# A change to a kernel

A Trainium2 kernel in raw Bass. Each change is traced through the code before it is run; then its result is given, and at the end why.

## The inputs

From the reference program:

~~~python
kernel_name = 'mk_flamingo_gated_d2_seqx_r8_9461d8'
~~~

The reference program's inputs, by name, type and shape:

~~~text
x: float32 [32, 64, 128]
ctx_1024: float32 [32, 64, 128]
g_xattn: float32 [2]
g_ffn: float32 [2]
L0_xattn_gamma_x: float32 [128]
L0_xattn_beta_x: float32 [128]
L0_xattn_gamma_l: float32 [128]
L0_xattn_beta_l: float32 [128]
L0_xattn_Wq: float32 [128, 512]
L0_xattn_Wkv: float32 [128, 1024]
L0_xattn_Wo: float32 [512, 128]
L0_ffn_W_r: float32 [128, 128]
L0_ffn_W_k: float32 [128, 128]
L0_ffn_W_v: float32 [128, 128]
L0_ffn_mu_r: float32 [128]
L0_ffn_mu_k: float32 [128]
L1_ffn_router_w: float32 [8, 128]
L1_ffn_w1: float32 [8, 512, 128]
L1_ffn_b1: float32 [8, 512]
L1_ffn_w2: float32 [8, 128, 512]
L1_ffn_b2: float32 [8, 128]
~~~

## The kernel

This version passes the check below. Parts that the changes do not touch are left out, as marked.

~~~python
from contextlib import ExitStack
import numpy as np
import concourse.bass as bass
from concourse import mybir
FP32, FP16, BF16, I32 = mybir.dt.float32, mybir.dt.float16, mybir.dt.bfloat16, mybir.dt.int32
ALU, ACT, AXL = mybir.AluOpType, mybir.ActivationFunctionType, mybir.AxisListType
B, T, D = 32, 64, 128
TB = 2
NT = B // TB
EPS = 1e-5
H0, HD0 = 8, 64
NP = H0 // 2
INNER = H0 * HD0
H1, HD1 = 16, 8
E, F = 8, 512
FC = F // 128
REG = B * T + 128
NULL = E * REG
TOK = B * T
SLOTS = 40
ROW = D + 2
# ... lines 22 to 27 stand in the diff
        self.eng, self.sem, self.base, self.n = eng, sem, 0, 0
    def at(self, base):
        self.base, self.n = base, 0
# ... lines 31 to 38 stand in the diff
    with eng.Fori(1, last // 2) as i:
        body(2 * i, 0)
        body(2 * i + 1, 1)
def slots(eng, body):
    for j in range(4):
        body(j, j)
    with eng.Fori(1, SLOTS // 4 - 1) as i:
        for j in range(4):
            body(4 * i + j, j)
    for j in range(4):
        body(SLOTS - 4 + j, j)
def turns_and_routes(eng, turn, routes):
    turn(0, 0)
    turn(1, 1)
    with eng.Fori(1, 4) as i:
        turn(2 * i, 0)
        turn(2 * i + 1, 1)
    for t in range(8, NT):
        if t - 1 in routes:
            routes[t - 1]()
        turn(t, t % 2)
def after(k, n):
    return not isinstance(k, int) or k >= n
def program(nc, a, out):
    ctx = ExitStack()
    with ctx:
        def sb(name, shape, dt=FP32):
            return ctx.enter_context(nc.sbuf_tensor(name, shape, dt))
        def sem(name):
# ... lines 68 to 109 left out
        def sb0(name, shape, dt=FP32):
            return early.enter_context(nc.sbuf_tensor(name, shape, dt))
# ... lines 112 to 115 left out
        wo_sb = sb0("wo_sb", [128, NP, D])
# ... lines 117 to 120 left out
        wk_s = sb0("wk_s", [128, 2, INNER], FP16)
        wkr_s = sb0("wkr_s", [128, 2, INNER], FP16)
        wvT = sb0("wvT", [128, NP, D])
        wvo = sb0("wvo", [128, H0, D])
        stat = sb0("stat", [128, B, 6])
        mv = sb0("mv", [128, B, 2])
        nwt = sb0("nwt", [128, 6, B])
        scale_j = sb0("scale_j", [128, B])
        bias_j = sb0("bias_j", [128, B])
        xn = sb0("xn", [128, 2, TB, D])
        x_s = sb0("x_s", [128, 2, 2, TB, D], FP16)
        xT = sb0("xT", [128, 2, 2, TB, 128], FP16)
        kT = sb0("kT", [128, 2, NP, TB, 128])
        kT_b = sb0("kT_b", [128, 2, NP, TB, 128], BF16)
        qT = sb0("qT", [128, 2, NP, TB, 2, T])
        qT_b = sb0("qT_b", [128, 2, NP, TB, 2, T], BF16)
        kcos = sb0("kcos", [128, 2, NP, TB, T])
        ksin = sb0("ksin", [128, 2, NP, TB, T])
        nmax = sb0("nmax", [128, 2, TB, NP], BF16)
# ... lines 140 to 145 stand in the diff
        early = ExitStack()
        zT = sb0("zT", [128, 2, GT * TB, T + 1])
        mixed = sb0("mixed", [128, 2, 2, GT * TB, T])
        act_k = sb0("act_k", [128, 2, GT * D])
        recept = sb0("recept", [128, 2, GT * D])
        k1_s = sb0("k1_s", [128, 2, NT * D], FP16)
        v1_s = sb0("v1_s", [128, 2, NT * D], FP16)
        qr = sb0("qr", [128, 2, 2, D])
        q_st = sb0("q_st", [128, 2, H1, 4, 8], FP16)
        k_st = sb0("k_st", [128, 2, H1, 4, 8], FP16)
        v_bd = sb0("v_bd", [128, 2, 2, H1 // 2, TB, 17], FP16)
        qT1 = sb0("qT1", [128, 2, 4, 128], FP16)
        qT2 = sb0("qT2", [128, 2, 4, 128], FP16)
        kT1 = sb0("kT1", [128, 2, 4, 128], FP16)
        q_bd = sb0("q_bd", [128, 2, 4, TB, 4, T], FP16)
        k_bd = sb0("k_bd", [128, 2, 4, TB, 4, T], FP16)
# ... lines 162 to 185 left out
            spent[k] += n
            assert spent[k] <= E * FC * D
            axes = "abc"[:len(shape)]
            flat = (w1_raw, w2_raw)[k][:, :, :].rearrange("p a b -> p (a b)")[:, at:at + n]
            return flat.rearrange("p (" + " ".join(axes) + ") -> p " + " ".join(axes), **dict(zip(axes[1:], shape[1:])))
        row_buf = over(0, 2, RT, ROW)
        zTr = over(0, RT * D)
        rt = over(0, 14, RT, E)
        big = over(1, 2, SLOTS, E)
        rows = over(1, 4, ROW)
        hid = over(1, 2, FC, 128)
        y_out = over(1, 4, D)
        rows_d = nc.dram_tensor("rows_by_expert", (NULL + 128, ROW), FP32, kind="Internal").ap()
        y_d = nc.dram_tensor("results", (2 * TOK + (E + 1) * 128 + SLOTS * 128, D), FP32, kind="Internal").ap()
        bank = [ctx.enter_context(nc.psum_tensor(f"bank{i}", [128, 512], FP32)) for i in range(8)]
        s = {}
# ... lines 202 to 208 stand in the diff
            "c_exp c_ph c_pl c_pv c_o c_x3 "
            "moe_in moe_in2 d_w d_wl d_ws moe_consts pads_up "
            "r_z r_zT r_zTs r_log r_less r_exp r_pick r_rank r_slots r_sent r_tab r_pad "
            "e_row0 e_row1 e_row2 e_row3 e_turn e_xT e_ex e_gate e_up e_hid e_y e_out e_sent0 e_sent1 e_sent2 e_sent3 "
            "f_y0 f_y1 f_y2 f_y3 f_half f_x"
        ).split():
            s[name] = sem(name)
        block = ctx.enter_context(nc.Block())
        @block.sync
        def _(sp):
            ctx_rows = a["ctx_1024"].rearrange("b t d -> t b d")
            x_rows = a["x"].rearrange("b t d -> t b d")
            jt = joint[:, :].rearrange("p (b d) -> p b d", d=D)
            for c in range(4):
                bs = slice(c * 8, c * 8 + 8)
                sp.dma_start(jt[0:64, bs, :], ctx_rows[:, bs, :]).then_inc(s[f"x_in{c}"], 16)
                sp.dma_start(jt[64:128, bs, :], x_rows[:, bs, :]).then_inc(s[f"x_in{c}"], 16)
            for t, dst in ((a["L0_xattn_gamma_x"], gamma_j[0:64, :]), (a["L0_xattn_gamma_l"], gamma_j[64:128, :]),
                           (a["L0_xattn_beta_x"], beta_j[0:64, :]), (a["L0_xattn_beta_l"], beta_j[64:128, :])):
                sp.dma_start(dst, t.partition_broadcast(64)).then_inc(s["consts_in"], 16)
# ... lines 229 to 234 left out
            for n, name in enumerate(("L0_ffn_W_r", "L0_ffn_W_k", "L0_ffn_W_v")):
                sp.dma_start(ffn_raw[:, n, :], a[name]).then_inc(s["ffn_in"], 16)
            for n, name in enumerate(("L0_ffn_mu_r", "L0_ffn_mu_k")):
                sp.dma_start(mix_w[:, n:n + 1], a[name].rearrange("(d a) -> d a", a=1)).then_inc(s["ffn_in"], 16)
            for t, dst in (("cos1", cos1[:, :]), ("sin1", sin1[:, :]), ("q_ext", q_ext[:, :, :]), ("k_ext", k_ext[:, :, :])):
                sp.dma_start(dst, a[t]).then_inc(s["c_consts"], 16)
# ... lines 241 to 247 left out
            for t, dst in (("tri", tri[:, :]), ("tile_no", tile_no[:, :]), ("region", region[:, :]), ("tok_id", tok_id[:, :]),
                           ("pad_at", pad_at[:, :])):
                sp.dma_start(dst, a[t]).then_inc(s["moe_consts"], 16)
# ... lines 251 to 266 left out
            for j in range(4):
                sp.wait_ge(s[f"e_sent{j}"], SLOTS // 4 * 16)
            yv = y_d[0:2 * TOK, :].rearrange("(c n p) d -> p c n d", p=128, n=NT)
            for gi in range(NG):
                for c in range(2):
                    sp.dma_start(joint[:, c * NT * D + gi * GT * D:c * NT * D + (gi + 1) * GT * D].rearrange("p (n d) -> p n d", d=D),
                                 yv[:, c, gi * GT:(gi + 1) * GT, :]).then_inc(s[f"f_y{gi}"], 16)
            ov = out.rearrange("(n b) t d -> (b t) n d", b=TB)
            for gi in range(NG):
                sp.wait_ge(s["f_x"], gi + 1)
                sp.dma_start(ov[:, gi * GT:(gi + 1) * GT, :],
                             x_res[:, gi * GT * D:(gi + 1) * GT * D].rearrange("p (n d) -> p n d", d=D)).then_inc(s["out_done"], 16)
            sp.wait_ge(s["out_done"], NG * 16)
        @block.gpsimd
        def _(pool):
            g = nc.gpsimd
# ... lines 283 to 288 stand in the diff
            g.memset(pad_rows[:, :, :], 0.0).then_inc(s["pads_up"], 1)
            g.memset(ones_h[:, :], 1.0).then_inc(s["q_zero"], 1)
            st.wait()
            g.affine_select(out=ident[:, :], in_=ident[:, :], compare_op=ALU.not_equal, fill=1.0,
                            base=0, pattern=[[-1, 128]], channel_multiplier=1).then_inc(s["ident_up"], 1)
            pool.wait_ge(s["ident_up"], 1)
            g.tensor_copy(ident_h[:, :], ident[:, :]).then_inc(s["ident_up"], 1)
            g.tensor_copy(ident_b[:, :], ident[:, :]).then_inc(s["ident_up"], 1)
            for r in range(8):
                i = g.tensor_copy(select[:, r, :], ident[0:8, r:r + 1].to_broadcast([8, 128]))
            i.then_inc(s["select_up"], 1)
            pool.wait_ge(s["consts_in"], 8 * 16)
            def cast(dst, src, shape):
                one = ones_f[:, :]
# ... lines 303 to 338 stand in the diff
            turn(0, 0)
            turn(1, 1)
            with pool.Fori(1, NT // 2 - 1) as i:
# ... lines 342 to 348 stand in the diff
                g.tensor_tensor(out=act_k[:, u], in0=act_k[:, u], in1=act_k[:, u], op=ALU.mult).then_inc(s["b_sq"], 1)
            st.at(0)
            pool.wait_ge(s["c_consts"], 64)
            for u in range(2):
                g.tensor_copy(q_st[:, u, :, 3, :], q_ext[:, :, :])
                i = g.tensor_copy(k_st[:, u, :, 3, :], k_ext[:, :, :])
            i.then_inc(s["c_ext"], 1)
            g.memset(q_bd[:, :, :, :, :, :], 0.0)
            g.memset(k_bd[:, :, :, :, :, :], 0.0)
            g.memset(v_bd[:, :, :, :, :, :], 0.0).then_inc(s["c_zero"], 1)
            pool.wait_ge(s["c_zero"], 1)
            pool.wait_ge(s["c_kv"], 1)
            def stack(t, u):
                if not (isinstance(t, int) and t < 2):
                    pool.wait_ge(s["c_pv"], t - 1)
                kh, kl = (k1_s[:, j, bass.ds(t * D, D)].rearrange("p (h e) -> p h e", e=8) for j in range(2))
# ... lines 365 to 382 left out
            def send(k, j):
                pool.wait_ge(s["e_out"], k + 1)
                if not isinstance(k, int) or k + 2 < SLOTS:
# ... lines 386 to 393 left out
        def _(act):
# ... lines 395 to 397 left out
            act.dma_start(wo_sb[:, :, :], a["L0_xattn_Wo"].rearrange("(p r) n -> r p n", r=128)).then_inc(s["weights_in"], 16)
            act.wait_ge(s["consts_in"], 8 * 16)
            g.activation(tanh_g[:, :], gates[:, :], ACT.Tanh).then_inc(s["tanh_ready"], 1)
            act.wait_ge(s["wv_turned"], 1)
            g.activation(wvT[:, :, :], bank[6][:, :].rearrange("p (a d) -> p a d", d=D), ACT.Copy).then_inc(s["wv_copied"], 1)
            for half in range(2):
                act.wait_ge(s["wvo_mm"], half + 1)
                g.activation(wvo[:, half:H0:2, :], bank[4 + half][:, :].rearrange("p (a d) -> p a d", d=D),
                             ACT.Copy).then_inc(s["wvo_up"], 1)
            act.wait_ge(s["q_zero"], 1)
            def x_turned(t, u):
                act.wait_ge(s["a_turn"], t + 1)
                g.activation(xT[:, u], bank[2][:, 0:256].bitcast(FP16).rearrange("p (h b k) -> p h b k", h=2, b=TB),
                             ACT.Copy).then_inc(s["a_xT"], 1)
            def qk(t, u):
                act.wait_ge(s["a_projq"], t + 1)
# ... lines 414 to 425 stand in the diff
                    g.activation(prob[:, u, :, b, :], bank[6 + b][:, :].rearrange("p (h q) -> p h q", h=H0), ACT.Exp,
                                 scale=HD0 ** -0.5).then_inc(s["a_exp"], 1)
            def ax_out(t, u):
                for b in range(TB):
                    act.wait_ge(s["a_ax"], TB * t + b + 1)
                    g.activation(ax[:, u, :, b, :], bank[6 + b][:, :].rearrange("p (h q) -> p h q", h=H0), ACT.Copy).then_inc(s["a_axs"], 1)
            def nmax_out(t, u):
                act.wait_ge(s["a_nturn"], t + 1)
                g.activation(nmaxT[:, u, :], bank[3][0:8, 64:128].bitcast(BF16), ACT.Copy).then_inc(s["a_nmaxT"], 1)
            x_turned(0, 0)
            qk(0, 0)
            nmax_out(0, 0)
            def turn(t, u, more=True):
                if more:
                    x_turned(t + 1, 1 - u)
                if not (isinstance(t, int) and t < 2):
                    act.wait_ge(s["a_ph"], TB * (t - 1))
                    act.wait_ge(s["a_pl"], TB * (t - 1))
                exps(t, u)
# ... lines 445 to 452 stand in the diff
                ax_out(t, u)
                if more:
                    nmax_out(t + 1, 1 - u)
            turn(0, 0)
            turn(1, 1)
            with act.Fori(1, NT // 2 - 1) as i:
                turn(2 * i, 0)
                turn(2 * i + 1, 1)
            turn(NT - 2, 0)
            turn(NT - 1, 1, False)
            act.wait_ge(s["ffn_turned"], 1)
            g.activation(ffn_wT[:, :, :], bank[3][:, 0:384].rearrange("p (a d) -> p a d", d=D), ACT.Copy)
            g.activation(b1T[:, :], bank[3][:, 384:384 + E * FC], ACT.Copy)
            g.activation(rwT[:, :], bank[3][:, 416:416 + E], ACT.Copy).then_inc(s["ffn_wT_up"], 1)
            def z_out(gi, u):
# ... lines 468 to 470 left out
                g.activation(zT[:, u, :, 1:T + 1], bank[2][:, :].rearrange("p (b q) -> p b q", q=T), ACT.Copy).then_inc(s["b_zTs"], 1)
            def weights_out(k):
                act.wait_ge(s["d_w"], k + 1)
                dst = w1_s[:, 0, :] if k < E else w2T[:, :]
                g.activation(dst[:, F * (k % E):F * (k % E + 1)], bank[k % 2][:, :], ACT.Copy).then_inc(s["d_ws"], 1)
# ... lines 476 to 492 left out
            def k_q1_out(t, u):
                act.wait_ge(s["c_turn"], t + 1)
                pt = bank[0][:, :].bitcast(FP16).rearrange("p (a g k) -> p a g k", a=2, g=4)
                if not (isinstance(t, int) and t < 2):
                    act.wait_ge(s["c_sT"], t - 1)
                    act.wait_ge(s["c_kbd"], t - 1)
                g.activation(kT1[:, u], pt[:, 0], ACT.Copy).then_inc(s["c_k_out"], 1)
                g.activation(qT1[:, u], pt[:, 1], ACT.Copy).then_inc(s["c_q1_out"], 1)
            def q2_out(t, u):
                act.wait_ge(s["c_turn2"], t + 1)
                if not (isinstance(t, int) and t < 2):
                    act.wait_ge(s["c_qbd"], t - 1)
                g.activation(qT2[:, u], bank[1][:, 0:256].bitcast(FP16).rearrange("p (g k) -> p g k", g=4), ACT.Copy).then_inc(s["c_q2_out"], 1)
            def exp1(t, u):
                act.wait_ge(s["c_sT"], t + 1)
                if not (isinstance(t, int) and t < 2):
# ... lines 509 to 515 left out
                g.activation(p1_s[:, u, 0], p1[:, u], ACT.Copy).then_inc(s["c_ph"], 1)
            k_q1_out(0, 0)
            q2_out(0, 0)
            def turn1(t, u):
                more = not isinstance(t, int) or t < NT - 1
                if more:
                    k_q1_out(t + 1, 1 - u)
                exp1(t, u)
                if more:
                    q2_out(t + 1, 1 - u)
            def route_turned(r):
                for half in range(2):
                    act.wait_ge(s["r_zT"], 2 * r + half + 1)
                    g.activation(zTr[:, 512 * half:512 * half + 512], bank[7][:, :], ACT.Copy).then_inc(s["r_zTs"], 1)
# ... lines 530 to 547 left out
        def _(vec):
            g = nc.vector
            st = Steps(vec, s["vec_step"])
            def rsqrt(y, v, tmp, out_sem=None):
# ... lines 552 to 556 left out
                st.done(g.tensor_scalar(out=y.bitcast(I32), in0=bits.bitcast(I32), scalar1=-1.0, scalar2=float(RSQRT_MAGIC),
                                        op0=ALU.mult, op1=ALU.add))
                for k in range(3):
# ... lines 560 to 564 left out
                    st.done(g.scalar_tensor_tensor(out=y, in0=sq, scalar=1.5, in1=y, op0=ALU.add, op1=ALU.mult))
# ... lines 566 to 574 left out
            st.done(g.tensor_scalar(out=var, in0=mv[:, :, 1], scalar1=EPS, scalar2=None, op0=ALU.add))
# ... lines 576 to 584 left out
            st.done(g.tensor_scalar(out=w[hi], in0=w[hi], scalar1=EPS, scalar2=None, op0=ALU.add))
# ... lines 586 to 592 left out
            def norm(t, u):
                for b in range(TB):
                    i = g.tensor_scalar(out=xn[:, u, b, :], in0=joint[:, bass.ds((TB * t + b) * D, D)],
                                        scalar1=scale_j[:, bass.ds(TB * t + b, 1)], scalar2=bias_j[:, bass.ds(TB * t + b, 1)],
                                        op0=ALU.mult, op1=ALU.add)
                i.then_inc(s["a_norm"], 1)
            norm(0, 0)
            norm(1, 1)
            vec.wait_ge(s["weights_in"], 48)
            wk_raw = wkv_raw[:, 0:INNER]
            for raw, split in ((wq_raw[:, :], wq_s), (wk_raw, wk_s)):
                st.done(g.tensor_copy(split[:, 0, :], raw))
                st.wait()
                st.done(g.tensor_tensor(out=split[:, 1, :], in0=raw, in1=split[:, 0, :], op=ALU.subtract))
            st.wait()
            for hl in range(2):
                src = wk_s[:, hl, :].rearrange("p (h a d) -> p h a d", a=2, d=HD0 // 2)
                dst = wkr_s[:, hl, :].rearrange("p (h a d) -> p h a d", a=2, d=HD0 // 2)
                for half in range(2):
                    i = g.tensor_copy(dst[:, :, half, :], src[:, :, 1 - half, :])
            i.then_inc(s["w_split"], 1)
# ... lines 614 to 632 stand in the diff
                                op=ALU.subtract).then_inc(s["a_pl"], 1)
            def maxima(t, u):
                for b in range(TB):
                    vec.wait_ge(s["a_s"], TB * t + b + 1)
                    g.tensor_reduce(out=nmax[:, u, b, :], in_=bank[4 + b][:, :].rearrange("p (a k) -> p a k", a=NP), axis=AXL.X,
                                    op=ALU.max, negate=True).then_inc(s["a_nmax"], 1)
            def denominators(t, u):
                vec.wait_ge(s["a_den"], t + 1)
                st.done(g.reciprocal(rden[:, u, :], bank[3][:, 0:H0]))
                st.wait()
                g.tensor_scalar(out=rden[:, u, :], in0=rden[:, u, :], scalar1=tanh_g[:, 0:1], scalar2=None, op0=ALU.mult).then_inc(s["a_rden"], 1)
            def residual(t, u):
                vec.wait_ge(s["a_y"], t + 1)
# ... lines 646 to 665 stand in the diff
                    vec.wait_ge(s["a_split"], t + 1)
                    norm(t + 2, u)
# ... lines 668 to 674 stand in the diff
                    if p % 2 == 1:
                        prob_low(t, u, p // 2)
                if more:
                    rope_sum(t + 1, v)
                denominators(t, u)
                if more:
                    if not (isinstance(t, int) and t < 1):
                        vec.wait_ge(s["a_nturn"], t)
                    maxima(t + 1, v)
                residual(t, u)
            turn(0, 0)
            turn(1, 1)
            with vec.Fori(1, NT // 2 - 1) as i:
                turn(2 * i, 0)
                turn(2 * i + 1, 1)
            turn(NT - 2, 0, 1)
            turn(NT - 1, 1, 0)
            st.at(n0 + per * NT)
            def layer_norm(first, count, dst, u, ready):
# ... lines 694 to 701 left out
                st.done(g.tensor_scalar(out=var, in0=mv4[:, u, 0:count, 1], scalar1=EPS, scalar2=None, op0=ALU.add))
                rsqrt(y, var, (h, sq, bits))
                st.wait()
                for j in range(count):
                    i = g.tensor_scalar(out=dst[:, j * D:(j + 1) * D], in0=x_res[:, bass.ds((first + j) * D, D)],
                                        scalar1=mv4[:, u, j, 0:1], scalar2=y[:, j:j + 1], op0=ALU.subtract, op1=ALU.mult)
                i.then_inc(ready, 1)
            vec.wait_ge(s["ffn_in"], 80)
            st.done(g.tensor_scalar(out=mix_w[:, 2:4], in0=mix_w[:, 0:2], scalar1=-1.0, scalar2=1.0, op0=ALU.mult, op1=ALU.add))
            st.done(g.tensor_scalar(out=half_g[:, :], in0=tanh_g[:, 2:3], scalar1=0.5, scalar2=None, op0=ALU.mult))
            st.done(g.memset(zT[:, :, :, 0:1], 0.0))
            vec.wait_ge(s["a_x1"], NT)
# ... lines 714 to 717 left out
            def ffn_mix(gi, u):
# ... lines 719 to 725 left out
                for j in range(2):
                    i = g.scalar_tensor_tensor(out=mixed[:, u, j], in0=now, scalar=mix_w[:, j:j + 1], in1=mixed[:, u, j],
                                               op0=ALU.mult, op1=ALU.add)
                i.then_inc(s["b_mix"], 1)
            def ffn_tail(gi, u):
                vec.wait_ge(s["b_v"], gi + 1)
                vec.wait_ge(s["b_tanh"], gi + 1)
                st.done(g.scalar_tensor_tensor(out=recept[:, u], in0=recept[:, u], scalar=1.0, in1=bank[6][:, :], op0=ALU.add, op1=ALU.mult))
                st.wait()
                xr = x_res[:, gi * GT * D:(gi + 1) * GT * D]
                g.scalar_tensor_tensor(out=xr, in0=recept[:, u], scalar=half_g[:, 0:1], in1=xr, op0=ALU.mult, op1=ALU.add).then_inc(s["b_x2"], 1)
            def weights_low(k):
                vec.wait_ge(s["d_ws"], k + 1)
                c = slice(F * k, F * (k + 1))
                g.tensor_tensor(out=w1_s[:, 1, c], in0=bank[k % 2][:, :], in1=w1_s[:, 0, c], op=ALU.subtract).then_inc(s["d_wl"], 1)
# ... lines 741 to 751 left out
            def rotate(src, tmp, dst, n):
                hs, ht, hd = (x.rearrange("p (h e) -> p h e", e=8) for x in (src, tmp, dst))
# ... lines 754 to 758 left out
                st.done(g.tensor_tensor(out=dst, in0=dst, in1=tmp, op=ALU.add))
# ... lines 760 to 774 left out
            g.tensor_tensor(out=k1_s[:, 1], in0=z1, in1=k1_s[:, 0], op=ALU.subtract)
            g.tensor_tensor(out=v1_s[:, 1], in0=ctx_tok[:, :], in1=v1_s[:, 0], op=ALU.subtract).then_inc(s["c_kv"], 1)
# ... lines 777 to 781 left out
            def queries(t, u):
                if not (isinstance(t, int) and t < 2):
# ... lines 784 to 791 left out
                g.tensor_tensor(out=q_st[:, u, :, 1, :], in0=qf, in1=q_st[:, u, :, 0, :], op=ALU.subtract).then_inc(s["c_q"], 1)
            def blocks(t, u, src, dst, ready):
                for i in range(4):
                    r = slice(32 * i, 32 * i + 32)
                    last = g.tensor_copy(dst[r, u, :, :, i, :].rearrange("p g b k -> p (g b) k"),
# ... lines 797 to 808 left out
            def q_blocks(t, u):
                vec.wait_ge(s["c_q2_out"], t + 1)
                if not (isinstance(t, int) and t < 2):
                    vec.wait_ge(s["c_sT"], t - 1)
                blocks(t, u, qT2, q_bd, s["c_qbd"])
            def p_low(t, u):
                vec.wait_ge(s["c_ph"], t + 1)
                g.tensor_tensor(out=p1_s[:, u, 1], in0=p1[:, u], in1=p1_s[:, u, 0], op=ALU.subtract).then_inc(s["c_pl"], 1)
            def output1(t, u):
# ... lines 818 to 828 left out
                xr = x_res[:, bass.ds(t * D, D)]
                g.scalar_tensor_tensor(out=xr, in0=o1[:, u], scalar=tanh_g[:, 1:2], in1=xr, op0=ALU.mult, op1=ALU.add).then_inc(s["c_x3"], 1)
# ... lines 831 to 835 left out
            n1 = st.base + st.n - 2 * 7
            per1 = 7 + 5
            extra = [0]
            def before(t):
                base = n1 + 14 + extra[0] + per1 * t
                return base - 7 * max(0, t - (NT - 2)) if isinstance(t, int) else base
            def turn1(t, u):
                more = 2 if not isinstance(t, int) or t < NT - 2 else NT - 1 - t
                st.at(before(t))
                if more:
# ... lines 846 to 848 left out
                if more:
                    q_blocks(t + 1, 1 - u)
                if more == 2:
# ... lines 852 to 861 left out
            def route_rows(r):
# ... lines 863 to 871 left out
                st.done(g.tensor_tensor(out=rows16[:, 0, :, D:2 * D], in0=zz, in1=rows16[:, 0, :, 0:D], op=ALU.subtract))
                st.wait()
                st.done(g.tensor_copy(rows16[:, 1, :, 0:2 * D], rows16[:, 0, :, 0:2 * D]))
            def prefix(src, spare, n):
                dst, other = spare
                cols = lambda x, lo, hi: x[:, :, lo:hi] if len(x.shape) == 3 else x[:, lo:hi]
                step = 1
                while step < n:
                    st.done(g.tensor_copy(cols(dst, 0, step), cols(src, 0, step)))
                    st.done(g.tensor_tensor(out=cols(dst, step, n), in0=cols(src, step, n), in1=cols(src, 0, n - step), op=ALU.add))
                    st.wait()
                    src, dst, other = dst, other, dst
                    step *= 2
                return src
            def route_gates(r):
# ... lines 887 to 895 left out
                g.tensor_tensor(out=ex, in0=lg, in1=m1, op=ALU.subtract).then_inc(s["r_less"], 1)
# ... lines 897 to 900 left out
                st.done(g.tensor_reduce(out=rs[:, 0], in_=above, axis=AXL.X, op=ALU.add))
                st.wait()
                st.done(g.tensor_scalar(out=rs[:, 0], in0=rs[:, 0], scalar1=-1.0, scalar2=2.0, op0=ALU.mult, op1=ALU.add))
# ... lines 904 to 908 left out
                st.done(g.tensor_tensor(out=above, in0=above, in1=equal, op=ALU.add))
                st.wait()
                g.tensor_copy(picked[:, :, :], above).then_inc(s["r_pick"], 1)
            def route_weights(r):
# ... lines 913 to 917 left out
                st.done(g.tensor_reduce(out=rs[:, 1], in_=ex, axis=AXL.X, op=ALU.add))
# ... lines 919 to 924 left out
            def route_slots(r):
# ... lines 926 to 929 left out
                if r:
                    st.done(g.tensor_tensor(out=per_e[:, 0], in0=region[:, :], in1=count[:, 0], op=ALU.add))
                    st.done(g.tensor_tensor(out=count[:, 1], in0=count[:, 0], in1=bank[7][:, RT * E:RT * E + E], op=ALU.add))
# ... lines 933 to 936 left out
                st.done(g.tensor_tensor(out=pos, in0=rank, in1=first.unsqueeze(1).to_broadcast([128, RT, E]), op=ALU.add))
# ... lines 938 to 941 left out
                st.done(g.tensor_reduce(out=rs[:, 4], in_=pos, axis=AXL.X, op=ALU.add))
                st.wait()
                st.done(g.tensor_tensor(out=rs[:, 5], in0=rs[:, 4], in1=rs[:, 3], op=ALU.subtract))
# ... lines 945 to 948 left out
                st.done(g.tensor_tensor(out=gb, in0=gates_, in1=ga, op=ALU.subtract))
                st.wait()
                st.done(g.tensor_reduce(out=row_buf[:, 0, :, D + 1], in_=ga, axis=AXL.X, op=ALU.add))
                st.done(g.tensor_reduce(out=row_buf[:, 1, :, D + 1], in_=gb, axis=AXL.X, op=ALU.add))
                st.done(g.tensor_copy(row_buf[:, 0, :, D], tok_id[:, RT * r:RT * r + RT]))
                st.done(g.tensor_scalar(out=row_buf[:, 1, :, D], in0=tok_id[:, RT * r:RT * r + RT], scalar1=float(TOK), scalar2=None, op0=ALU.add))
# ... lines 955 to 958 left out
            def tables():
# ... lines 960 to 962 left out
                st.done(g.tensor_scalar(out=per_ei[:, 0], in0=total, scalar1=127.0, scalar2=None, op0=ALU.add))
                st.done(g.tensor_tensor(out=per_ei[:, 1], in0=total, in1=region[:, :], op=ALU.add))
# ... lines 965 to 976 left out
                st.done(g.tensor_reduce(out=expert, in_=past[:, :, 0:E - 1], axis=AXL.X, op=ALU.add))
                st.wait()
                st.done(g.tensor_reduce(out=first, in_=nts[:, :, 0:E - 1], axis=AXL.X, op=ALU.add))
                st.wait()
                st.done(g.tensor_tensor(out=row, in0=tile_no[:, :], in1=first, op=ALU.subtract))
                st.done(g.tensor_scalar(out=gap, in0=expert, scalar1=float(REG), scalar2=None, op0=ALU.mult))
                st.wait()
                st.done(g.scalar_tensor_tensor(out=row, in0=row, scalar=128.0, in1=gap, op0=ALU.mult, op1=ALU.add))
                st.wait()
                st.done(g.tensor_scalar(out=gap, in0=row, scalar1=-1.0, scalar2=float(NULL), op0=ALU.mult, op1=ALU.add))
# ... lines 987 to 989 left out
                st.done(g.tensor_tensor(out=row, in0=row, in1=gap, op=ALU.add))
# ... lines 991 to 1000 left out
            def rows_out(k, j):
# ... lines 1002 to 1005 left out
                if after(k, 4):
                    vec.wait_ge(s[f"e_sent{j}"], 16 * (k // 4) if isinstance(k, int) else 4 * (k - j))
                g.tensor_tensor(out=y_at[:, j:j + 1], in0=rows[:, j, D:D + 1], in1=null_off[:, bass.ds(k, 1)], op=ALU.add).then_inc(s["e_ex"], 1)
# ... lines 1009 to 1013 left out
            def expert_turn(k, j):
                if not isinstance(k, int) or k + 2 < SLOTS:
# ... lines 1016 to 1021 left out
            for gi in range(NG):
# ... lines 1023 to 1025 left out
                g.tensor_tensor(out=x_res[:, c], in0=x_res[:, c], in1=joint[:, c], op=ALU.add).then_inc(s["f_half"], 1)
                vec.wait_ge(s["f_half"], gi + 1)
                g.tensor_tensor(out=x_res[:, c], in0=x_res[:, c], in1=joint[:, NT * D + gi * GT * D:NT * D + (gi + 1) * GT * D],
                                op=ALU.add).then_inc(s["f_x"], 1)
        @block.tensor
        def _(pe):
# ... lines 1032 to 1034 left out
            for p in range(NP):
# ... lines 1036 to 1038 left out
            for h in range(H0):
                r = slice(64 * (h % 2), 64 * (h % 2) + 64)
                i = g.matmul(bank[4 + h % 2][:, (h // 2) * D:(h // 2 + 1) * D], wvT[r, h // 2, :], wo_sb[r, h // 2, :], start=True, stop=True)
                if h >= H0 - 2:
                    i.then_inc(s["wvo_mm"], 1)
            pe.wait_ge(s["w_split"], 1)
            pe.wait_ge(s["q_zero"], 1)
            pe.wait_ge(s["select_up"], 1)
            def turn_x(t, u):
                pe.wait_ge(s["a_split"], t + 1)
                for hl in range(2):
                    for b in range(TB):
                        i = g.transpose(bank[2][:, 0:256].bitcast(FP16)[:, (hl * TB + b) * 128:(hl * TB + b + 1) * 128],
                                        x_s[:, u, hl, b, :], ident_h[:, :])
                i.then_inc(s["a_turn"], 1)
            def product(dst, w, x, cols):
                for n, (i, j) in enumerate(((0, 0), (0, 1), (1, 0))):
                    last = g.matmul(dst, w[:, i, cols], x[j], start=n == 0, stop=n == 2)
                return last
            def project(t, u):
                pe.wait_ge(s["a_xT"], t + 1)
                for p in range(NP):
# ... lines 1061 to 1075 stand in the diff
                                     kT_b[:, u, p, b, :], start=True, stop=True)
                    i.then_inc(s["a_s"], 1)
            def turn_max(t, u):
                pe.wait_ge(s["a_nmax"], TB * (t + 1))
                g.transpose(bank[3][0:8, 64:128].bitcast(BF16), nmax[:, u].rearrange("p b a -> p (b a)"), ident_b[:, :]).then_inc(s["a_nturn"], 1)
            def scores_t(t, u):
                pe.wait_ge(s["a_nmaxT"], t + 1)
                pe.wait_ge(s["a_k"], t + 1)
                pe.wait_ge(s["a_q"], t + 1)
                pe.wait_ge(s["a_qk"], NP * (t + 1))
                if not (isinstance(t, int) and t == 0):
                    pe.wait_ge(s["a_axs"], TB * t)
                for b in range(TB):
                    for p in range(NP):
                        d = bank[6 + b][:, p * 128:(p + 1) * 128]
                        g.matmul(d, kT[:, u, p, b, :], qT[:, u, p, b].rearrange("p h q -> p (h q)"), start=True, stop=False)
                        i = g.matmul(d, select[:, b * NP + p, :], nmaxT[:, u, :], start=False, stop=True)
                    i.then_inc(s["a_sT"], 1)
            def attend(t, u):
                pe.wait_ge(s["a_pl"], TB * (t + 1))
                pe.wait_ge(s["a_nmaxT"], t + 1)
                for h in range(H0):
# ... lines 1098 to 1101 left out
                for b in range(TB):
                    for n, (i, j) in enumerate(((0, 0), (0, 1), (1, 0))):
                        last = g.matmul(bank[6 + b][:, :], x_s[:, u, i, b, :], prob_s[:, u, j, :, b, :], start=n == 0, stop=n == 2)
                    last.then_inc(s["a_ax"], 1)
            def project_out(t, u):
                pe.wait_ge(s["a_axs"], TB * (t + 1))
                for h in range(H0):
                    i = g.matmul(bank[h // 4][:, (h % 4) * D:(h % 4 + 1) * D], ax[:, u, h].rearrange("p b q -> p (b q)"),
                                 wvo[:, h, :], start=True, stop=True)
                i.then_inc(s["a_y"], 1)
            pe.wait_ge(s["wvo_up"], 2)
            turn_x(0, 0)
            project(0, 0)
            scores(0, 0)
            turn_max(0, 0)
            def turn(t, u, more=True):
                v = 1 - u
                if more:
                    pe.wait_ge(s["a_q"], t + 1)
# ... lines 1121 to 1132 stand in the diff
                    pe.wait_ge(s["a_rden"], t + 1)
                    turn_max(t + 1, v)
            turn(0, 0)
            turn(1, 1)
            with pe.Fori(1, NT // 2 - 1) as i:
                turn(2 * i, 0)
                turn(2 * i + 1, 1)
            turn(NT - 2, 0)
            turn(NT - 1, 1, False)
            pe.wait_ge(s["ffn_in"], 80)
            pe.wait_ge(s["a_rden"], NT)
            for n in range(3):
                i = g.transpose(bank[3][:, n * D:(n + 1) * D], ffn_raw[:, n, :], ident[:, :])
            pe.wait_ge(s["moe_in"], 48)
            g.transpose(bank[3][:, 384:384 + E * FC], b1_raw[:, :], ident[0:E * FC, 0:E * FC])
            g.transpose(bank[3][:, 416:416 + E], rw_raw[:, :], ident[0:E, 0:E]).then_inc(s["ffn_turned"], 1)
# ... lines 1149 to 1185 left out
            pe.wait_ge(s["a_x1"], NT)
# ... lines 1187 to 1196 left out
            def turn_kq(t, u):
                pe.wait_ge(s["c_st"], t + 1)
                pe.wait_ge(s["c_q"], t + 1)
                if not (isinstance(t, int) and t == 0):
                    pe.wait_ge(s["c_q1_out"], t)
                pt = bank[0][:, :].bitcast(FP16)
                for a_, x in enumerate((k_st, q_st)):
# ... lines 1204 to 1207 left out
            def scores1(t, u):
                pe.wait_ge(s["c_kbd"], t + 1)
                pe.wait_ge(s["c_q1_out"], t + 1)
                if not (isinstance(t, int) and t == 0):
# ... lines 1212 to 1217 left out
            def turn_q2(t, u):
                pe.wait_ge(s["c_max"], t + 1)
                if not (isinstance(t, int) and t == 0):
# ... lines 1221 to 1225 left out
            def scores1_t(t, u):
                pe.wait_ge(s["c_qbd"], t + 1)
                if not (isinstance(t, int) and t == 0):
# ... lines 1229 to 1234 left out
            def attend1(t, u):
                pe.wait_ge(s["c_pl"], t + 1)
                if not (isinstance(t, int) and t == 0):
                    pe.wait_ge(s["c_x3"], t)
                for p in range(H1 // 2):
                    for n, (i, j) in enumerate(((0, 0), (0, 1), (1, 0))):
# ... lines 1241 to 1248 left out
            def turn1(t, u):
                more = not isinstance(t, int) or t < NT - 1
                if more:
                    turn_kq(t + 1, 1 - u)
                scores1_t(t, u)
                if more:
# ... lines 1255 to 1284 left out
            def turn_rows(k, j):
                pe.wait_ge(s[f"e_row{j}"], 16 * (k // 4 + 1) if isinstance(k, int) else 4 * (k - j) + 16)
# ... lines 1287 to 1292 left out
            def up(k, j):
# ... lines 1294 to 1297 left out
                for c in range(FC):
                    for n, (a_, b_) in enumerate(((0, 0), (0, 1), (1, 0))):
# ... lines 1300 to 1302 left out
            def down(k, j):
# ... lines 1304 to 1307 left out
                dst = bank[4 + j % 2][:, 0:D]
                g.matmul(dst, ones_row[:, :], b2_row[:, bass.ds(expert * D, D)], start=True, stop=False)
                for c in range(FC):
                    i = g.matmul(dst, hid[:, j % 2, c], w2T[:, bass.ds(expert * F + c * 128, 128)], start=False, stop=c == FC - 1)
# ... lines 1312 to 1317 left out
            def expert_turn(k, j):
                if not isinstance(k, int) or k + 2 < SLOTS:
                    turn_rows(k + 2, (j + 2) % 4)
                if not isinstance(k, int) or k + 1 < SLOTS:
# ... lines 1322 to 1374 left out
~~~

## The check

Each version is built for the chip and then run in the instruction-level simulator with its race detector on. The run must end, and the outputs must be finite and agree with the reference within bounds. A version can fail by a data race, a semaphore race, a deadlock, NaN or inf, wrong values, a read of memory that it has not written, or a refusal by the build. The simulator fills memory that was never written with NaN and refuses most reads of bytes that still belong to an earlier tile.

## Change 1, to the kernel above

~~~diff
--- before.py
+++ after.py
@@ -22,6 +22,7 @@
 RT = 8
 GT = 4
 NG = NT // GT
+K_PAIRS = ((2, 4), (3, 5), (0, 0), (1, 1))
 RSQRT_MAGIC = 0x5F3759DF
 class Steps:
     def __init__(self, eng, sem):
@@ -31,8 +32,8 @@
     def done(self, instruction):
         self.n += 1
         return instruction.then_inc(self.sem, 1)
-    def wait(self):
-        self.eng.wait_ge(self.sem, self.base + self.n)
+    def wait(self, but=0):
+        self.eng.wait_ge(self.sem, self.base + self.n - but)
 def steady(eng, body, last):
     body(0, 0)
     body(1, 1)
@@ -140,6 +141,7 @@
         nmaxT = sb0("nmaxT", [8, 2, 128], BF16)
         prob = sb0("prob", [128, 2, H0, TB, T])
         prob_s = sb0("prob_s", [128, 2, 2, H0, TB, T], FP16)
+        y_odd = sb0("y_odd", [128, D])
         rden = sb0("rden", [128, 2, H0])
         ax = sb0("ax", [128, 2, H0, TB, T])
         early.close()
@@ -202,7 +204,7 @@
         for name in (
             "consts_in weights_in x_in0 x_in1 x_in2 x_in3 x_res_in out_done ident_up select_up vec_step pool_step q_zero tanh_ready "
             "w_split wv_turned wv_copied wvo_mm wvo_up stats_up "
-            "a_norm a_split a_turn a_xT a_proj a_projq a_q a_qk a_rope a_k a_kb a_qb a_s a_nmax a_nturn a_nmaxT "
+            "a_norm a_split a_turn a_xT a_proj a_projq a_q a_qk a_rope a_k a_kb a_s a_nmax a_nturn a_nmaxT "
             "a_sT a_exp a_ph a_pl a_den a_rden a_ax a_axs a_y a_x1 "
             "ffn_in ffn_turned ffn_wT_up zT_zero half_up b_z b_zT b_zTs b_mix b_k b_r b_tanh b_relu b_sq b_v b_x2 "
             "c_consts kv_in c_kv c_ext c_zero c_z c_q c_st c_turn c_k_out c_q1_out c_kbd c_s c_max c_turn2 c_q2_out c_qbd c_sT "
@@ -283,6 +285,7 @@
             st = Steps(pool, s["pool_step"])
             st.done(g.memset(ident[:, :], 0.0))
             st.done(g.memset(qT[:, :, :, :, :, :], 0.0))
+            st.done(g.memset(qT_b[:, :, :, :, :, :], 0.0))
             st.done(g.memset(ones_f[:, :], 1.0))
             st.done(g.memset(ones_row[:, :], 1.0))
             st.done(g.memset(ones_sq[:, :], 1.0))
@@ -303,36 +306,33 @@
                 for _ in range(len(shape) - 2):
                     one = one.unsqueeze(1)
                 return g.tensor_tensor(out=dst, in0=src, in1=one.to_broadcast(shape), op=ALU.mult)
-            def split(t, u):
+            def affine(t, u):
                 pool.wait_ge(s["a_norm"], t + 1)
                 x = xn[:, u, :, :]
                 st.done(g.tensor_tensor(out=x, in0=x, in1=gamma_j[:, :].unsqueeze(1).to_broadcast([128, TB, D]), op=ALU.mult))
                 st.wait()
                 st.done(g.tensor_tensor(out=x, in0=x, in1=beta_j[:, :].unsqueeze(1).to_broadcast([128, TB, D]), op=ALU.add))
-                st.wait()
-                st.done(cast(x_s[:, u, 0], x, [128, TB, D]))
-                st.wait()
-                g.tensor_tensor(out=x_s[:, u, 1], in0=x, in1=x_s[:, u, 0], op=ALU.subtract).then_inc(s["a_split"], 1)
+            def split(t, u):
+                st.wait()
+                st.done(cast(x_s[:, u, 0], xn[:, u, :, :], [128, TB, D]))
+                st.wait()
+                g.tensor_tensor(out=x_s[:, u, 1], in0=xn[:, u, :, :], in1=x_s[:, u, 0], op=ALU.subtract).then_inc(s["a_split"], 1)
             def prob_high(t, u):
                 for b in range(TB):
                     pool.wait_ge(s["a_exp"], TB * t + b + 1)
                     cast(prob_s[:, u, 0, :, b, :], prob[:, u, :, b, :], [128, H0, T]).then_inc(s["a_ph"], 1)
-            def k_low(t, u):
-                pool.wait_ge(s["a_k"], t + 1)
-                pool.wait_ge(s["a_qk"], NP * (t + 1))
-                cast(kT_b[:, u].rearrange("p a b k -> p (a b k)"), kT[:, u].rearrange("p a b k -> p (a b k)"), [128, NP * TB * 128]).then_inc(s["a_kb"], 1)
             n0 = st.n
-            split(0, 0)
-            split(1, 1)
-            k_low(0, 0)
             per = 3
+            for t in range(2):
+                affine(t, t)
+                split(t, t)
             def turn(t, u, more=True):
                 st.at(n0 + 2 * per + per * t)
+                if more:
+                    affine(t + 2, u)
                 if not (isinstance(t, int) and t < 2):
                     pool.wait_ge(s["a_ax"], TB * (t - 1))
                 prob_high(t, u)
-                if more is not None:
-                    k_low(t + 1, 1 - u)
                 if more:
                     pool.wait_ge(s["a_ax"], TB * (t + 1))
                     split(t + 2, u)
@@ -342,7 +342,7 @@
                 turn(2 * i, 0)
                 turn(2 * i + 1, 1)
             turn(NT - 2, 0, False)
-            turn(NT - 1, 1, None)
+            turn(NT - 1, 1, False)
             for gi in range(NG):
                 u = gi % 2
                 pool.wait_ge(s["b_relu"], gi + 1)
@@ -414,12 +414,14 @@
                 qq = bank[2][:, :].rearrange("p (a b q) -> p a b q", a=NP, b=TB)
                 for h in range(2):
                     r = slice(64 * h, 64 * h + 64)
-                    i = g.activation(qT[r, u, :, :, h, :], qq[r], ACT.Copy)
+                    g.activation(qT[r, u, :, :, h, :], qq[r], ACT.Copy)
+                    i = g.activation(qT_b[r, u, :, :, h, :], qq[r], ACT.Copy)
                 i.then_inc(s["a_q"], 1)
-                for p in range(NP):
-                    act.wait_ge(s["a_rope"], NP * t + p + 1)
-                    kk = bank[p % 2][:, 0:256].rearrange("p (b k) -> p b k", b=TB)
-                    g.activation(kT[:, u, p, :, 64:128], kk[:, :, 64:128], ACT.Copy).then_inc(s["a_qk"], 1)
+                for n, (p, k) in enumerate(K_PAIRS):
+                    act.wait_ge(s["a_rope"], NP * t + n + 1)
+                    kk = bank[k][:, 0:256].rearrange("p (b k) -> p b k", b=TB)
+                    g.activation(kT[:, u, p, :, 64:128], kk[:, :, 64:128], ACT.Copy)
+                    g.activation(kT_b[:, u, p, :, 64:128], kk[:, :, 64:128], ACT.Copy).then_inc(s["a_qk"], 1)
             def exps(t, u):
                 for b in range(TB):
                     act.wait_ge(s["a_sT"], TB * t + b + 1)
@@ -445,8 +447,7 @@
                 if more:
                     if not (isinstance(t, int) and t < 1):
                         act.wait_ge(s["a_sT"], TB * t)
-                        act.wait_ge(s["a_kb"], t)
-                        act.wait_ge(s["a_qb"], t)
+                        act.wait_ge(s["a_s"], TB * t)
                     qk(t + 1, 1 - u)
                 if not (isinstance(t, int) and t < 2):
                     act.wait_ge(s["a_y"], t - 1)
@@ -614,19 +615,20 @@
             vec.wait_ge(s["consts_in"], 8 * 16)
             vec.wait_ge(s["x_res_in"], 16)
             vec.wait_ge(s["tanh_ready"], 1)
-            def rope(t, u, p):
-                vec.wait_ge(s["a_proj"], NP * t + p + 1)
-                kk = bank[p % 2][:, 0:256].rearrange("p (b k) -> p b k", b=TB)[:, :, 0:64]
-                kr = bank[p % 2][:, 256:384].rearrange("p (b k) -> p b k", b=TB)
+            def rope(t, u, n):
+                p, k = K_PAIRS[n]
+                vec.wait_ge(s["a_proj"], NP * t + n + 1)
+                kk = bank[k][:, 0:256].rearrange("p (b k) -> p b k", b=TB)[:, :, 0:64]
+                kr = bank[k][:, 256:384].rearrange("p (b k) -> p b k", b=TB)
                 g.tensor_tensor(out=kcos[:, u, p], in0=kk, in1=cos0[:, :].unsqueeze(1).to_broadcast([128, TB, T]), op=ALU.mult)
                 g.tensor_tensor(out=ksin[:, u, p], in0=kr, in1=sin0[:, :].unsqueeze(1).to_broadcast([128, TB, T]), op=ALU.mult).then_inc(s["a_rope"], 1)
             def rope_sum(t, u):
                 vec.wait_ge(s["a_rope"], NP * (t + 1))
-                g.tensor_tensor(out=kT[:, u, :, :, 0:64].rearrange("p a b k -> p (a b) k"), in0=kcos[:, u].rearrange("p a b k -> p (a b) k"),
+                kx = kT[:, u, :, :, 0:64].rearrange("p a b k -> p (a b) k")
+                g.tensor_tensor(out=kx, in0=kcos[:, u].rearrange("p a b k -> p (a b) k"),
                                 in1=ksin[:, u].rearrange("p a b k -> p (a b) k"), op=ALU.add).then_inc(s["a_k"], 1)
-                vec.wait_ge(s["a_q"], t + 1)
-                g.tensor_copy(qT_b[:, u].rearrange("p a b h q -> p (a b h q)"),
-                              qT[:, u].rearrange("p a b h q -> p (a b h q)")).then_inc(s["a_qb"], 1)
+                vec.wait_ge(s["a_k"], t + 1)
+                g.tensor_copy(kT_b[:, u, :, :, 0:64].rearrange("p a b k -> p (a b) k"), kx).then_inc(s["a_kb"], 1)
             def prob_low(t, u, b):
                 vec.wait_ge(s["a_ph"], TB * t + b + 1)
                 g.tensor_tensor(out=prob_s[:, u, 1, :, b, :], in0=prob[:, u, :, b, :], in1=prob_s[:, u, 0, :, b, :],
@@ -646,20 +648,22 @@
                 vec.wait_ge(s["a_rden"], t + 1)
                 xr = x_res[:, bass.ds(t * D, D)]
                 for h in range(H0):
-                    if h:
-                        st.wait()
-                    i = g.scalar_tensor_tensor(out=xr, in0=bank[h // 4][:, (h % 4) * D:(h % 4 + 1) * D], scalar=rden[:, u, h:h + 1],
-                                               in1=xr, op0=ALU.mult, op1=ALU.add)
-                    if h < H0 - 1:
-                        st.done(i)
+                    if h >= 2:
+                        st.wait(1)
+                    y, r = bank[h // 4][:, (h % 4) * D:(h % 4 + 1) * D], rden[:, u, h:h + 1]
+                    dst = y_odd[:, :] if h % 2 else xr
+                    if h == 1:
+                        st.done(g.tensor_scalar(out=dst, in0=y, scalar1=r, scalar2=None, op0=ALU.mult))
                     else:
-                        i.then_inc(s["a_x1"], 1)
+                        st.done(g.scalar_tensor_tensor(out=dst, in0=y, scalar=r, in1=dst, op0=ALU.mult, op1=ALU.add))
+                st.wait()
+                g.tensor_tensor(out=xr, in0=xr, in1=y_odd[:, :], op=ALU.add).then_inc(s["a_x1"], 1)
             n0 = st.n
             for p in range(NP):
                 rope(0, 0, p)
             rope_sum(0, 0)
             maxima(0, 0)
-            per = H0
+            per = H0 + 1
             def turn(t, u, more=2):
                 st.at(n0 + per * t)
                 if more == 2:
@@ -668,7 +672,7 @@
                 v = 1 - u
                 if more and not (isinstance(t, int) and t < 1):
                     vec.wait_ge(s["a_sT"], TB * t)
-                    vec.wait_ge(s["a_kb"], t)
+                    vec.wait_ge(s["a_s"], TB * t)
                 for p in range(NP):
                     if more:
                         rope(t + 1, v, p)
@@ -1061,15 +1065,19 @@
                     i = product(bank[2][:, p * 128:(p + 1) * 128], wq_s, [xT[:, u, j, :, 64:128] for j in range(2)],
                                 slice(p * 128, (p + 1) * 128))
                 i.then_inc(s["a_projq"], 1)
-                for p in range(NP):
-                    if not (isinstance(t, int) and t == 0 and p < 2):
-                        pe.wait_ge(s["a_qk"], NP * t + p - 1)
+                for n, (p, k) in enumerate(K_PAIRS):
+                    if not (isinstance(t, int) and t == 0):
+                        if n == 0:
+                            pe.wait_ge(s["a_nmax"], TB * t)
+                        if n == 2 and not (isinstance(t, int) and t == 1):
+                            pe.wait_ge(s["a_x1"], t - 1)
                     cols = slice(p * 128, (p + 1) * 128)
-                    product(bank[p % 2][:, 0:256], wk_s, [xT[:, u, j].rearrange("p b k -> p (b k)") for j in range(2)], cols)
-                    product(bank[p % 2][:, 256:384], wkr_s, [xT[:, u, j, :, 0:64] for j in range(2)], cols).then_inc(s["a_proj"], 1)
+                    product(bank[k][:, 0:256], wk_s, [xT[:, u, j].rearrange("p b k -> p (b k)") for j in range(2)], cols)
+                    product(bank[k][:, 256:384], wkr_s, [xT[:, u, j, :, 0:64] for j in range(2)], cols).then_inc(s["a_proj"], 1)
             def scores(t, u):
-                pe.wait_ge(s["a_qb"], t + 1)
+                pe.wait_ge(s["a_q"], t + 1)
                 pe.wait_ge(s["a_kb"], t + 1)
+                pe.wait_ge(s["a_qk"], NP * (t + 1))
                 for b in range(TB):
                     for p in range(NP):
                         i = g.matmul(bank[4 + b][:, p * 128:(p + 1) * 128], qT_b[:, u, p, b].rearrange("p h q -> p (h q)"),
@@ -1121,12 +1129,9 @@
                     turn_x(t + 1, v)
                 scores_t(t, u)
                 if more:
-                    if not (isinstance(t, int) and t == 0):
-                        pe.wait_ge(s["a_x1"], t)
                     project(t + 1, v)
                 attend(t, u)
                 if more:
-                    pe.wait_ge(s["a_nmax"], TB * (t + 1))
                     scores(t + 1, v)
                 project_out(t, u)
                 if more:
~~~

### Trace

1. Hunks in order.
- `K_PAIRS` maps projection order n to (head pair, bank): (2,4), (3,5), (0,0), (1,1).
- `Steps.wait` gains `but`.
- `y_odd` [128, D] FP32 joins the early SBUF set (512 B per partition). `a_qb` goes.
- Pool: `qT_b` is zeroed; `split` is divided into `affine` and `split`; `k_low` goes.
- ScalarE: `qk` also writes `qT_b` and columns 64:128 of `kT_b`; its waits on `a_kb` and `a_qb` become one on `a_s`.
- VectorE: `rope` takes n; `rope_sum` writes `kT_b[..., 0:64]`; `residual` runs two chains; `per` becomes 9; a wait on `a_kb` becomes one on `a_s`.
- TensorE: `project` uses banks 4, 5, 0, 1 with new waits; `scores` waits on `a_q`, `a_kb`, `a_qk`; `turn` loses its waits on `a_x1` and `a_nmax`.

2. Banks 4 and 5. Does `project(T)` overwrite scores that `maxima` still reads? Its n == 0 wait is `pe.wait_ge(s["a_nmax"], TB * t)`. For T=1 that is 2, both reductions of `maxima(0)`; for T=8, 16; for T=15, 30. All reads up to T-1 are then complete. For T=0, the earlier users are the `wvo` products, and `pe.wait_ge(s["wvo_up"], 2)` stands before the first `project`. The next writer, `scores(T)`, waits for `a_kb` T+1 (after `a_k`, after `a_rope` at NP*(T+1)) and `a_qk` NP*(T+1), so both readers have left. The removed `a_nmax` wait before `scores` is subsumed by the earlier one.

3. Banks 0 and 1. `project(t+1)` stands between `project_out(t-1)` and `project_out(t)`. At n == 2 it waits for `a_x1` >= T-1 = t, which is `residual(t-1)` done. T=2 waits for 1, T=15 for 14. T=1 has no such wait: the only earlier contents are K pairs 0 and 1 of token 0, and `scores_t(0)` before it waited for `a_k` 1 and `a_qk` 4. `project_out(t)` follows `scores(t+1)`, whose waits cover the K readers of these banks.

4. The last turn has no `project`, so what orders `project_out(15)` after `residual(14)`? `attend(15)` waits for `a_pl` 32, incremented by `prob_low(15)`, which VectorE issues after `residual(14)`. The Trainium skill states that VectorE's queue is strict FIFO. Moreover, `residual(14)` ends its bank reads with a full `st.wait()` before the last add, so every bank read is complete before `prob_low(15)` can be issued.

5. Could VectorE and ScalarE meet in one bank? The Trainium skill counts two simultaneous reads of a bank and quadrant as a collision. ScalarE waits `a_rope` >= NP*t+n+1, so `rope(n)` has finished in bank k before ScalarE reads it. Meanwhile `rope(n+1)` reads the next bank: the order 4, 5, 0, 1 never repeats one within a token. The `maxima(t)` reads of 4 and 5 come before the projection by step 2. Bank 2 now has four ScalarE reads, with `a_q` on the last; the next `turn_x` waits for it.

6. `qT_b` and `kT_b`, slot v of t+1, were last read by `scores(t-1)`. Both ScalarE and VectorE wait `a_s` >= TB*t, the count after `scores(t-1)`: at t=1, 2; at t=14, 28. `kT` and `qT` keep the `a_sT` wait. At t=0 slot 1 is fresh. The first `qT_b` writer is ScalarE after `q_zero`, which rides on the later `ones_h` memset; Pool's cores are each FIFO and an instruction completes when all cores have finished, so the zeroing is complete. The off-diagonal halves stay zero because ScalarE writes only `qT_b[r, u, :, :, h, :]` for matching r and h. In `kT_b`, VectorE supplies 0:64 and ScalarE 64:128, with no overlap. `kx` is read after `vec.wait_ge(s["a_k"], t + 1)`.

7. VectorE step counts. `denominators` makes 1 and `residual` 8, hence 9 = `H0 + 1`; the final add counts on `a_x1`. With base 0 at the turn's start, h=2 waits for 3-1 = 2: the reciprocal and h=0, the writer of `xr`. h=3 waits for 3, so h=1 has written `y_odd`; h=7 waits for 7, so h=5 is done. Could h=1's increment stand in for h=0's? Both come from one FIFO engine, so increments arrive in issue order. The final `st.wait()` waits for 9. `y_odd` is first written by h=1 with `tensor_scalar`, so no unwritten read occurs. Its rewrite next turn follows that turn's `st.wait()` on the reciprocal, itself later than the add that read it. Operands are legal: one PSUM input, an SBUF [P,1] scalar and an SBUF tensor. Adding even and odd heads separately changes only fp32 rounding.

8. Pool counts: `affine` makes 2 and `split` 1, so `per = 3` holds. The prologue leaves n0+6; turn 0 starts there. In turn t, `split(t+2)` waits base+2 for the affine, then base+3 for the cast. `prob_high` between them adds no step. `x_s` is still protected by `a_ax` >= TB*(t+1). `xn` slot u is rewritten by `norm(t+2)` after `a_split` t+1.

9. Does moving `affine(t+2)` before `prob_high(t)` close a cycle? It needs `a_norm` t+3, made at the start of VectorE's turn t, which needs `residual(t-1)`, hence `project_out(t-1)`, hence Pool's turn t-1 only. `turn_x(t)` needs the split from Pool turn t-2. Turn 0 needs `norm(2)`, after `maxima(0)`, which needs `scores(0)`, fed by the prologue. No cycle there.

10. The other possible cycle: PE turn t, `project(t+1)`, waits for `maxima(t)` and `residual(t-1)`, both in VectorE's turn t-1, whose inputs are PE turn t-1. `attend(t)` needs `prob_low`, which is interleaved with `rope(t+1, n)`; all four projections precede `attend` on PE. ScalarE runs `exps(t)` before `qk(t+1)`, so `a_ph` can follow. Progress continues at T=1, a middle turn and T=15.

11. Names and space. Printed uses of `a_qb` are all removed. `y_odd` shifts `rden` and `ax` by 512 B; the arena total cannot be formed, as some of its lines are left out. In the later arena, the printed `zT` column memset follows `residual(15)` on VectorE. No operand changes memory to one its engine cannot reach: Pool gains only an SBUF memset.

12. Weighing: no fault was found. The riskiest new access is the K projection into the score banks 4 and 5, closed before by `a_nmax` >= TB*T and after by the waits of `scores` on `a_kb` and `a_qk`. Next is the `but=1` chain, closed by in-order increments. What remains uncertain is the unseen SBUF total. The forecast is that the version passes.

Verdict before the run: it passes the check (chance of passing: 88 in 100).

### Result

The version passed the check.

## Why change 1 passed

A near version read memory that it had not written, or went out of bounds:

~~~text
RuntimeError: Attempt to read data for sbuf tensor qT_b (id: 68) accessed memory that's partially uninitialized
~~~

From that version to this one:

~~~diff
--- before.py
+++ after.py
@@ -286,4 +286,5 @@
             st.done(g.memset(ident[:, :], 0.0))
             st.done(g.memset(qT[:, :, :, :, :, :], 0.0))
+            st.done(g.memset(qT_b[:, :, :, :, :, :], 0.0))
             st.done(g.memset(ones_f[:, :], 1.0))
             st.done(g.memset(ones_row[:, :], 1.0))
~~~

The easiest place to break was `qT_b`. Earlier, `rope_sum` filled it whole by copying `qT`, which Pool had zeroed. That copy is gone. ScalarE now writes `qT_b[r, u, :, :, h, :]` with `r = slice(64 * h, 64 * h + 64)`, so in each slot two of the four (partition half, h) blocks are never written by it. `scores` still feeds `qT_b[:, u, p, b]`, all 128 partitions and both h, to the matmul.

The added `st.done(g.memset(qT_b[:, :, :, :, :, :], 0.0))` supplies those blocks. It comes before the `ones_h` memset that raises `q_zero`, on which both ScalarE and TensorE wait. Later turns write the same diagonal blocks, so the zeros last.

The near version differs by that one line and stopped with `qT_b` "partially uninitialized"; the reader was likely the first matmul of `scores(0, 0)`, since the message does not name it. The deciding rule, that never-written bytes may as a rule not be read as an operand of a plain matmul, comes from the check and the message.

The new K banks hold too: `project` waits `a_nmax` >= `TB * t` before banks 4 and 5, and `a_x1` >= `t - 1` before banks 0 and 1, as the code shows.

On a chip. No chip run of this version is shown, and a pass in the simulator leaves that open.

The trace in hindsight. Step 6 decided it: it closes the `qT_b` access with the zeroing memset, `q_zero` and the h-matched writes ("The off-diagonal halves stay zero"). Step 12 ranked the K banks 4 and 5 as riskiest and did not list this one, though the near version failed here. The recount agrees: waits at 2, 3, 7 and 9 in the residual chain's `vec_step` count, `a_nmax` 2, 16 and 30, `a_s` 2 and 28. Step 11 left the SBUF total open because lines are left out; the pass settles that doubt for the build.

To carry over. When a whole-buffer copy is replaced by writes to some blocks of the buffer, check that every block a later matmul reads has another writer, such as a zeroing memset, ordered before that read.
